# A change to a kernel

A Trainium2 kernel in raw Bass. Each change is traced through the code before it is run; then its result is given, and at the end why.

## The inputs

From the reference program:

~~~python
kernel_name = 'mk_gnn_resnorm_d4_gnn_r8_260f5a'
~~~

The reference program's inputs, by name, type and shape:

~~~text
x: float32 [1250, 512]
src: int32 [21250]
dst: int32 [21250]
edge_attr_4: float32 [21250, 4]
edge_attr_8: float32 [21250, 8]
L0_gnn_W_gat: float32 [512, 512]
L0_gnn_att_src: float32 [8, 64]
L0_gnn_att_dst: float32 [8, 64]
L0_gnn_gat_bias: float32 [512]
L0_gnn_bn_gamma: float32 [512]
L0_gnn_bn_beta: float32 [512]
L0_gnn_W_skip: float32 [512, 512]
L0_gnn_b_skip: float32 [512]
L1_gnn_W_up0: float32 [128, 128]
L1_gnn_W_up1: float32 [128, 128]
L1_gnn_W_mlp1: float32 [8, 64]
L1_gnn_W_mlp2: float32 [64, 64]
L1_gnn_W_mlp3: float32 [64, 64]
L1_gnn_W_mlp4: float32 [64, 512]
L1_gnn_W_out0: float32 [256, 128]
L1_gnn_W_out1: float32 [256, 128]
L2_gnn_W: float32 [512, 512]
L2_gnn_a: float32 [1024, 1]
L2_gnn_base_w: float32 [512, 512]
L2_gnn_spline_w: float32 [512, 512, 8]
L3_gnn_w: float32 [512, 1024]
~~~

## The kernel

This version passes the check below. Parts that the changes do not touch are left out, as marked.

~~~python
import numpy as np
import concourse.bass as bass
from concourse import mybir
from contextlib import ExitStack
N, D, E = 1250, 512, 21250
H, C = 8, 64
MUL, HID = 128, 64
NP, NB = 125, 10
KT = D // 128
EC = E // NP
GT = 4
GS = GT * 128
G = (E + NB * (GS - 1)) // GS
G += G % 2
RW = 16
R_DL, R_SRCF, R_SRCI, R_Y, R_F = 0, 1, 2, 4, 8
# ... lines 17 to 40 left out
NDG = G // 2
DGB = 4
# ... lines 43 to 48 left out
assert E // (EXACT + 1) <= MAXBIG
assert NB % WR == 0 and G % 4 == 0
HB = NB // 2
assert E + NDB * 127 <= NT * 128 and G % 4 == 0
assert NP * NB == N and NP * EC == E and ROUNDS * SB == EC and ROUNDS % 2 == 1
class Chain:
    def __init__(self, eng, sem):
        self.eng, self.sem, self.n, self.i, self.per, self.at = eng, sem, 0, None, 0, 0
    def link(self, ins):
        ins.then_inc(self.sem, 1)
        self.at += 1
        if self.i is None:
# ... lines 61 to 64 left out
    def trail(self, ins):
        ins.then_inc(self.sem, 1)
        self.at += 1
        self.eng.wait_ge(self.sem, (0 if self.i is None else self.i * self.per) + (self.n + self.at - 1))
    def enter(self, i, per):
        self.i, self.per, self.at = i, per, 0
    def leave(self, times):
        assert self.at == self.per, (self.at, self.per)
        self.n += times * self.per
        self.i, self.at = None, 0
def build(nc, a, out):
# ... lines 76 to 83 left out
    with ctx:
# ... lines 85 to 88 left out
        def sem(name):
            return ctx.enter_context(nc.semaphore(name))
# ... lines 91 to 95 left out
        h3_rows = dram("h3_rows", (G // 2, 128, GS))
# ... lines 97 to 115 left out
        ident = sb("ident", [128, 128])
# ... lines 117 to 136 left out
        def at(off, shape, dt=f32):
            size = int(np.prod(shape[1:]))
            words = size if dt in (f32, f32r, i32, u32) else (size + 1) // 2
            assert off + words <= ARENA
            v = arena[:shape[0], off:off + words]
            if dt != f32:
                v = v.bitcast(dt)
            if len(shape) == 3:
                v = v.rearrange("p (a b) -> p a b", a=shape[1])
            if len(shape) == 4:
                v = v.rearrange("p (a b c) -> p a b c", a=shape[1], b=shape[2])
            return v
        PS = ctx.enter_context(nc.psum_tensor("PS", [128, 8, 512], f32))
# ... lines 150 to 164 left out
        assert o[0] <= 12000
# ... lines 166 to 170 left out
        h_sb = at(23120, [NP, NB, D])
# ... lines 172 to 184 left out
        uv = sb("uv", [NP, NB, 2 * H])
# ... lines 186 to 205 left out
        rec_sb = at(9300, [128, NDG, 2 * GT * RW])
        cnt_ev = at(28300, [NP, 3, HALF], u16)
        nomask = at(13000, [NP, NB, N], bf16)
        as_b = at(1020, [NP, 2, N])
        junk = at(3580, [NP, 2, N], bf16)
        uvrow_sb = at(28300, [2 * H, N])
        UV = at(0, [NP, 2, 2, N])
        wt = at(5000, [NP, WR, N])
        OT = at(13000, [128, KT, N])
        hs = at(19300, [NP, NB, 3 * C])
        rrow = at(21400, [128, N])
        drow = at(28300, [128, N])
        dcol = sb("dcol", [NP, 2, NB])
# ... lines 219 to 224 stand in the diff
        bst1 = sb("bst1", [128, KT, 5, 6])
        mv1 = sb("mv1", [128, KT, 2])
        scl1 = sb("scl1", [128, KT])
        shf1 = sb("shf1", [128, KT])
        acc = at(0, [128, NDB * 256])
        ring = at(10240, [128, 2 * GT, D])
        xT1 = at(14336, [128, KT, N])
        xup_st = at(19500, [NP, 2, D])
        prod = at(14336, [128, 4, 8 * MUL])
        sel4 = at(18944, [128, 4, 4 * DB])
        eq4 = at(22700, [128, 2, 4 * DB])
        h3 = at(23530, [128, 2, GS])
# ... lines 237 to 289 left out
        s_cntt_ps = sem("s_cntt_ps")
        s_cols_cp = sem("s_cols_cp")
        s_cols_ps = sem("s_cols_ps")
        s_const0 = sem("s_const0")
        s_consts = sem("s_consts")
        s_cslot_ok = sem("s_cslot_ok")
        s_dst_in = sem("s_dst_in")
        s_den_io = sem("s_den_io")
        s_den_ps = sem("s_den_ps")
        s_dve_chain = sem("s_dve_chain")
        s_e2_ok = sem("s_e2_ok")
        s_e_ok = sem("s_e_ok")
        s_empty_ok = sem("s_empty_ok")
        s_fin_ok = sem("s_fin_ok")
        s_h3_out2 = sem("s_h3_out2")
        s_h3_out3 = sem("s_h3_out3")
        s_ft_cp = sem("s_ft_cp")
        s_ft_ps = sem("s_ft_ps")
        s_gelu_ok = sem("s_gelu_ok")
        s_gidx_ok = sem("s_gidx_ok")
        s_gld_in0 = sem("s_gld_in0")
        s_gld_in1 = sem("s_gld_in1")
        s_gsum_ok = sem("s_gsum_ok")
        s_h3_in0 = sem("s_h3_in0")
        s_h3_in1 = sem("s_h3_in1")
        s_gc_ps = sem("s_gc_ps")
        s_h3_out0 = sem("s_h3_out0")
        s_h3_out1 = sem("s_h3_out1")
        s_h_cp = sem("s_h_cp")
        s_h_ps = sem("s_h_ps")
        s_head_free = sem("s_head_free")
        s_hid_ok = sem("s_hid_ok")
        s_hs_ok = sem("s_hs_ok")
# ... lines 323 to 328 left out
        s_mlp_done = sem("s_mlp_done")
# ... lines 330 to 379 left out
        s_uv2_in = sem("s_uv2_in")
# ... lines 381 to 384 left out
        s_uv_ok = sem("s_uv_ok")
        s_uvrow_ok = sem("s_uvrow_ok")
        s_uvt2_ps = sem("s_uvt2_ps")
# ... lines 388 to 410 left out
        s_y2_cp = sem("s_y2_cp")
        s_y3_cp = sem("s_y3_cp")
        s_y3_ps = sem("s_y3_ps")
        s_z_cp = sem("s_z_cp")
        s_zlo_ok = sem("s_zlo_ok")
        s_big_ok = sem("s_big_ok")
        s_big_ps = sem("s_big_ps")
        s_cntrow_out = sem("s_cntrow_out")
        s_zrow_out = sem("s_zrow_out")
        s_bigrow_in = sem("s_bigrow_in")
        s_z_ps = sem("s_z_ps")
        s_gath = [sem(f"s_gath{k}") for k in range(2 * GT)]
# ... lines 423 to 428 stand in the diff
        def fresh(m):
            return m % 2 == 1 and m + 1 < NM
        def products_in_order():
            yield from ((1, s) for s in range(4))
            for m in range(NM + 1):
                if m < NM:
                    yield from ((2, 2 * m + e) for e in (0, 0, 1, 1))
                if fresh(m):
                    yield from ((1, 2 * m + 2 + s) for s in range(4))
                if m >= 1:
                    yield from ((3, 2 * m - 2 + e) for e in (0, 0, 1, 1))
        def silus_in_order():
            yield from ((1, 0), (1, 1))
            for m in range(NM + 1):
                if m < NM:
                    yield 2, m
                if fresh(m):
                    yield 1, m + 1
                if m >= 1:
                    yield 3, m - 1
                if fresh(m):
# ... lines 450 to 455 stand in the diff
            return w.rearrange("(k p) n -> p k n", p=128)
        DEN_IO = 96 * (H // 2 - 1)
        def y2_bank(half, b):
            return (b + 6 + 5 * half) % 8
        def bass_row(v, p):
            return v.rearrange("(a n) -> a n", a=1).to_broadcast([p, v.shape[0]])
        @block.sync
        def _(sp):
            sp.dma_start(dsti, a["dst"].rearrange("(p e) -> p e", p=NP)).then_inc(s_dst_in, 16)
            sp.dma_start(srci, a["src"].rearrange("(p e) -> p e", p=NP)).then_inc(s_rec_in, 16)
            sp.dma_start(a4, a["edge_attr_4"].rearrange("(p e) k -> p e k", p=NP)).then_inc(s_rec_in, 16)
            sp.dma_start(a8, a["edge_attr_8"].rearrange("(p e) k -> p e k", p=NP)).then_inc(s_rec_in, 16)
            sp.dma_start(x_sb[:, HB:, :], a["x"].rearrange("(b p) n -> p b n", p=NP)[:, HB:, :]).then_inc(s_x_in1, 16)
            sp.wait_ge(s_wdiag_zero, 1)
            for q, name in enumerate(("L0_gnn_att_src", "L0_gnn_att_dst")):
                for h in range(H):
                    p0 = (h % 2) * C
                    sp.dma_start(att_d[p0:p0 + C, h // 2, q * H + h:q * H + h + 1], a[name][h:h + 1, :].rearrange("h c -> c h"))\
# ... lines 474 to 484 left out
                sp.dma_start(w_m2[q * HID:(q + 1) * HID, q * HID:(q + 1) * HID], a["L1_gnn_W_mlp2"]).then_inc(s_small_in, 16)
                sp.dma_start(w_m3[q * HID:(q + 1) * HID, q * HID:(q + 1) * HID], a["L1_gnn_W_mlp3"]).then_inc(s_small_in, 16)
            for q, name in enumerate(("L0_gnn_gat_bias", "L0_gnn_bn_gamma", "L0_gnn_bn_beta")):
                sp.dma_start(bnp[:, q, :], a[name]).then_inc(s_small_in, 16)
            sp.wait_ge(s_rows_cp, 3)
            sp.dma_start(as_rows, rows16).then_inc(s_rows_out, 16)
            sp.wait_ge(s_rows_out, 16)
            sp.wait_ge(s_max_stage, 1)
            def load_row(h):
                sp.dma_start(as_b[:, h % 2, :], as_rows[h:h + 1, :].to_broadcast([NP, N])).then_inc(s_asb_in0, 16)
            def hidden_out(n):
# ... lines 496 to 502 stand in the diff
                hidden_out(n)
            sp.wait_ge(s_uvrow_ok, 1)
            sp.dma_start(uv_rows, uvrow_sb).then_inc(s_rows_out, 16)
            sp.wait_ge(s_rows_out, 32)
            sp.wait_ge(s_uv_free, 2)
            for q in range(2):
                sp.dma_start(UV[:, 1, q, :], uv_rows[1 + q * H:2 + q * H, :].to_broadcast([NP, N])).then_inc(s_uv_in1, 16)
            with sp.Fori(0, H // 2 - 1) as i:
                for par in range(2):
                    sp.wait_ge(s_uv_free, i * 2 + (par + 3))
                    for q in range(2):
                        sp.dma_start(UV[:, par, q, :], uv_rows[bass.ds(i * 2 + (par + 2 + q * H), 1), :].to_broadcast([NP, N]))\
# ... lines 515 to 527 left out
            def load_recs(pair, par):
                sp.dma_start(gld[:, par, :], recs.rearrange("(p i t) k -> i p (t k)", i=NDG, t=TP)
# ... lines 530 to 577 left out
        def _(pool):
            pool.memset(upper[:], 1.0)
            pool.memset(ident[:], 0.0)
# ... lines 581 to 603 left out
            pool.affine_select(out=ident[:], in_=ident[:], compare_op=ALU.not_equal, fill=1.0, base=0,
# ... lines 605 to 614 left out
            for h in range(HROWS + 2, H):
                pool.wait_ge(s_asb_free, h + 1)
                pool.nop(nofuse=True)
                pool.dma_start(as_b[:, h % 2, :], as_rows[h:h + 1, :].to_broadcast([NP, N]))\
                    .then_inc(s_asb_in1 if h == HROWS + 2 else s_asb_in2, 16)
            pool.wait_ge(s_mlp_done, 1)
            pool.memset(hs[:, :, C:2 * C], 1.0).then_inc(s_hs1_ok, 1)
            with pool.Fori(0, H // 2 - 1) as i:
                pool.wait_ge(s_head_free, i * 2 + 4)
                pool.nop(nofuse=True)
                for q in range(2):
                    pool.dma_start(den_rows[bass.ds(i * 2 + q, 1), :], drow[q * C:q * C + 1, :]).then_inc(s_den_io, 16)
# ... lines 627 to 635 left out
                for q in range(2):
                    pool.dma_start(rrow[q * C:(q + 1) * C, :], rec_rows[bass.ds(i * 2 + q, 1), :].to_broadcast([C, N]))\
# ... lines 638 to 650 left out
            pool.dma_start(rrow[0:C, :], rec_rows[H - 2:H - 1, :].to_broadcast([C, N])).then_inc(s_den_io, 16)
# ... lines 652 to 684 left out
        def _(pe):
            t = nc.tensor
            def uv_transposes(src, nr, done, b0):
                for b in range(NB):
                    ins = t.transpose(PS[:nr, b0 + b // 4, (b % 4) * NP:(b % 4 + 1) * NP], src[:, b, 0:nr], ident[:NP, :NP])
# ... lines 690 to 707 left out
            def x_block(b):
# ... lines 709 to 712 left out
                for k in range(KT):
                    ins = t.transpose(PS[:, 4 + b % 2, k * 128:k * 128 + NP], x_sb[:, b, k * 128:(k + 1) * 128], ident[:NP, :NP])
# ... lines 715 to 721 left out
            def quad_rows(w, xt, q, bank, done):
                n0, n1 = q * 512, min(N, (q + 1) * 512)
                for k in range(KT):
                    ins = t.matmul(PS[32 * k:32 * k + 32, bank, 0:n1 - n0], w[:, k, :], xt[:, k, n0:n1], start=True, stop=True,
                                   tile_position=(0, 32 * k))
                ins.then_inc(done, 1)
            def row_part(q):
# ... lines 729 to 731 left out
                n0, n1 = q * 512, min(N, (q + 1) * 512)
                t.matmul(PS[:2 * H, 2 + q % 2, 0:n1 - n0], sel_r[:NP], rows4[:, n0:n1], start=True, stop=True).then_inc(s_rows_ps, 1)
            def w_transposed(c):
                if c >= 2:
                    pe.wait_ge(s_wa_cp, c - 1)
                for k in range(KT):
                    ins = t.transpose(PS[:, 2 + c % 2, k * 128:(k + 1) * 128], w_gat[:, k, c * 128:(c + 1) * 128], ident[:])
# ... lines 739 to 791 left out
            def count_pair(n):
# ... lines 793 to 797 left out
                for e in range(2):
                    for q, (n0, n1) in enumerate(((0, 512), (512, HALF))):
                        ins = t.matmul(PS[:NP, 2 * (n % 3) + q, 0:n1 - n0], oh_dst[:, n % (2 * WP), :, e],
                                       oh_src[:, 2 * (n % WP) + e, n0:n1], start=(e == 0), stop=(e == 1))
# ... lines 802 to 823 left out
            def max_rows(h):
                if h >= 2:
                    pe.wait_ge(s_asb_free, h + 1)
                for q in range(3):
                    n0, n1 = q * 512, min(N, (q + 1) * 512)
                    ins = t.matmul(PS[:NP, 3 * (h % 2) + q, 0:n1 - n0], ident[:2 * H, h:h + 1].to_broadcast([2 * H, NP]), rows16[:, n0:n1],
                                   start=True, stop=True)
                ins.then_inc(s_rows_ps, 1)
            def count_transposes(b, q):
# ... lines 833 to 836 left out
                for j in range(4 * q, min(NB, 4 * q + 4)):
                    o, c = PS[:NP, 6 + u % 2, (j % 4) * NP:(j % 4 + 1) * NP], cnt_f[:, b % 2, j * NP:(j + 1) * NP]
                    if j == b:
                        t.matmul(o, c, ident[:NP, :NP], start=True, stop=False)
                        ins = t.matmul(o, ident[:NP, :NP], ident[:NP, :NP], start=False, stop=True)
                    else:
                        ins = t.transpose(o, c, ident[:NP, :NP])
# ... lines 844 to 856 left out
            def feat_transposes(blk):
                if blk == 0:
                    pe.wait_ge(s_recs_clear, 16 * (NQ + 1))
                else:
                    pe.wait_ge(s_hid_ok, silu_no[1, blk * 2 - 1])
                if blk == 2:
                    pe.wait_ge(s_rec_ld1, 16)
                for d in range(width(blk)):
                    ins = t.transpose(PS[:, 0, d * 128:(d + 1) * 128], rec_sb[:, blk * DGB + d, :], ident[:])
# ... lines 866 to 872 left out
            def layer2(m):
                pe.wait_ge(s_hid_ok, max(silu_no[1, m], silu_no[2, m - 1] if m else 0))
                w = width(m // 2) * 128
                for e in range(2):
                    for q in range(2):
                        r, o = HID * q, HID * (q ^ e)
                        t.matmul(PS[o:o + HID, 4 + e, 0:w], w_m2[r:r + HID, r:r + HID], hid1[r:r + HID, (2 * m + e) % 4, 0:w],
                                 start=True, stop=True, tile_position=(r, o)).then_inc(s_mlp_ps, 1)
            def layer3(m):
                pe.wait_ge(s_hid_ok, max(silu_no[2, m], silu_no[3, m - 1] if m else 0))
                w = width(m // 2) * 128
                for e in range(2):
                    for q in range(2):
# ... lines 886 to 891 stand in the diff
                if m < NM:
                    layer2(m)
                    if m % 2 == 0 and m + 2 < NM:
                        feat_transposes(m // 2 + 1)
                    if fresh(m):
# ... lines 897 to 912 stand in the diff
            def den_columns():
                pe.wait_ge(s_head_free, H + 2)
                for b in range(NB):
                    ins = t.matmul(PS[:NP, 7, b:b + 1], drow[C:C + 1, b * NP:(b + 1) * NP], ones[C:C + 1, 0:1],
                                   start=True, stop=True, tile_position=(C, 0))
                ins.then_inc(s_den_ps, 1)
            def rec_rows():
                pe.wait_ge(s_rrow_ok, H // 2 + 1)
                for b in range(NB):
                    ins = t.matmul(PS[C:2 * C, b // 4, (b % 4) * NP:(b % 4 + 1) * NP],
                                   rcol[:, 1, b:b + 1].to_broadcast([NP, C]), ident[:NP, :NP], start=True, stop=True,
                                   tile_position=(0, C))
                ins.then_inc(s_den_ps, 1)
            def products_of_head(i, par):
                pe.wait_ge(s_hs_ok, i * 2 + (par + 1))
                pe.wait_ge(s_head_free, i * 2 + (par + 1))
                for sblk in range(NB):
                    pe.wait_ge(s_p_ok, i * (2 * NB) + (par * NB + sblk + 1))
                    for q in range(3):
                        n0, n1 = q * 512, min(N, (q + 1) * 512)
                        ins = t.matmul(PS[:, 3 * par + q, 0:n1 - n0], hs[:, sblk, par * C:par * C + 2 * C],
                                       wt[:, sblk % WR, n0:n1], start=(sblk == 0), stop=(sblk == NB - 1))
# ... lines 935 to 940 left out
            def back(b):
# ... lines 942 to 945 left out
                for k in range(KT):
                    ins = t.transpose(PS[:NP, 6 + b % 2, k * 128:(k + 1) * 128], OT[:, k, b * NP:(b + 1) * NP], ident[:])
                ins.then_inc(s_o_ps, 1)
            def x1_transposes(b):
# ... lines 950 to 952 left out
                for k in range(4):
                    src = x_sb[:, b, 0:MUL] if k == 0 else x_sb[:, b, MUL + k - 1:D:3]
                    ins = t.transpose(PS[:, 4 + b % 2, k * 128:k * 128 + NP], src, ident[:NP, :NP])
# ... lines 956 to 966 left out
            def w2_transposed(c):
                if c >= 1:
                    pe.wait_ge(s_wa_cp, KT + c + 1)
                for k in range(KT):
                    ins = t.transpose(PS[:, c % 2, k * 128:(k + 1) * 128], w_l2[:, k, c * 128:(c + 1) * 128], ident[:])
                ins.then_inc(s_wt_ps, 1)
            pe.wait_ge(s_gelu_ok, 1)
            for b in range(NB + 3):
                if b == 5:
                    pe.wait_ge(s_wl2_in, 32)
                    t.transpose(PS[:, 1, 0:2 * KT], a2r[:], ident[:2 * KT, :2 * KT]).then_inc(s_wt_ps, 1)
# ... lines 978 to 1030 left out
            def x2_transposes(b):
# ... lines 1032 to 1034 left out
                for k in range(KT):
                    ins = t.transpose(PS[:, 6 + b % 2, k * 128:k * 128 + NP], x_sb[:, b, k * 128:(k + 1) * 128], ident[:NP, :NP])
                ins.then_inc(s_xt_ps, 1)
            def msg_transposes(b):
                for h in range(2):
                    if b >= 2:
                        pe.wait_ge(s_mt_cp, 2 * (b - 2) + h + 1)
                    for k in range(4):
                        c0 = (4 * b + k) * 256 + h * 128
                        ins = t.transpose(PS[:, 2 * (b % 2) + h, k * 128:(k + 1) * 128], acc[:, c0:c0 + 128], ident[:])
# ... lines 1045 to 1068 left out
            for q in range(3):
                n0, n1 = q * 512, min(N, (q + 1) * 512)
                pe.wait_ge(s_r4_cp, 4 + q)
                t.matmul(PS[:NP, 3 + q, 0:n1 - n0], sel_r[:, 1:2].to_broadcast([128, NP]), rows4b[:, n0:n1], start=True, stop=True)\
# ... lines 1073 to 1076 left out
            def half_rows(hf):
                pe.wait_ge(s_uv2_ok, hf + 1)
                for q in range(2):
                    for j in range(HB):
                        ins = t.matmul(PS[:NP, 4 * hf + 2 * q + j // 4, (j % 4) * NP:(j % 4 + 1) * NP],
                                       uv[:, hf * HB + j, q:q + 1].to_broadcast([NP, NP]), ident[:NP, :NP], start=True, stop=True)
                        if j >= 3:
                            ins.then_inc(s_uvt2_ps, 1)
# ... lines 1085 to 1087 left out
            def agg_part(w, b0, k, c0=0, c1=N):
                for q in range(-(-(c1 - c0) // 512)):
                    n0, n1 = c0 + q * 512, min(c1, c0 + (q + 1) * 512)
                    ins = t.matmul(PS[:, b0 + q, 0:n1 - n0], w, P50[:, k, n0:n1], start=(k == 0), stop=(k == NB - 1))
# ... lines 1092 to 1094 left out
            for hf in range(2):
                pe.wait_ge(s_uv2_in, 6 + 4 * (hf + 1))
# ... lines 1097 to 1102 left out
            def column_sums():
                pe.wait_ge(s_l2_cp, 4)
                pe.wait_ge(s_psum_ok, NB - 1)
                for q in range(3):
                    n0, n1 = q * 512, min(N, (q + 1) * 512)
                    ins = t.matmul(PS[:, 5 + q, 0:n1 - n0], ones[:NP, 0:128], Psum[:, n0:n1], start=True, stop=True)
# ... lines 1109 to 1154 left out
            def x3_transposes(b):
# ... lines 1156 to 1158 left out
                for k in range(KT):
                    ins = t.transpose(PS[:, 1 + b % 2, k * 128:k * 128 + NP], x_sb[:, b, k * 128:(k + 1) * 128], ident[:NP, :NP])
# ... lines 1161 to 1216 left out
        def _(act):
# ... lines 1218 to 1223 left out
            def evac_T(dst, done, copied, banks, n0, layer, then):
                if layer:
                    ln_sqrt(layer, 0)
                for b in range(NB):
                    if layer and b + 1 < NB:
                        ln_sqrt(layer, b + 1)
                    act.wait_ge(done, n0 + b + 1)
                    A(dst[:, :, b * NP:(b + 1) * NP],
                      PS[:, banks[b % 2], :].rearrange("p (k n) -> p k n", k=KT)[:, :, 0:NP], ACT.Copy).then_inc(copied, 1)
# ... lines 1233 to 1236 left out
            def evac_uv(dst, nr, b0, ok, done):
                act.wait_ge(done, 1)
                for q in range(3):
                    n0, n1 = q * 4 * NP, min(N, (q + 1) * 4 * NP)
                    ins = A(dst[:, n0:n1], PS[:nr, b0 + q, 0:n1 - n0], ACT.Copy)
                ins.then_inc(ok, 1)
            def scale_lanes(j):
# ... lines 1244 to 1246 left out
                for n in range(SB):
                    r, e, c = (j % SBUFS) * PR + n // 2, n % 2, j * SB + n
                    ins = A(lane_dl[:, r, :, e], lane_oh[:, r, :, e], ACT.Copy, scale=dl1[:, c:c + 1])
                ins.then_inc(s_lane_cp, 1)
            def gat_out(b):
                act.wait_ge(s_h_ps, b + 1)
                A(h_sb[:, b, :], PS[:NP, 6 + b % 2, :], ACT.Copy).then_inc(s_h_cp, 1)
            def w_transposed(c):
                act.wait_ge(s_wt_ps, c + 1)
                A(wgT[:, c, :], PS[:, 2 + c % 2, :], ACT.Copy).then_inc(s_wa_cp, 1)
            for b in range(NB):
                act.wait_ge(s_xt_ps, b + 1)
                A(xT[:, :, b * NP:(b + 1) * NP],
                  PS[:, 4 + b % 2, :].rearrange("p (k n) -> p k n", k=KT)[:, :, 0:NP], ACT.Copy).then_inc(s_xt_cp, 1)
# ... lines 1261 to 1266 left out
            A(wa[:, :, 0:2 * H], PS[:, 2, 0:KT * 2 * H].rearrange("p (k n) -> p k n", k=KT), ACT.Copy).then_inc(s_wa_cp, 1)
            for b in range(HB, NB - 2):
                gat_out(b)
            def quad_out(q, bank):
                n0, n1 = q * 512, min(N, (q + 1) * 512)
                act.wait_ge(s_r4_ps, q + 1)
                A(rows4[:, n0:n1], PS[:NP, bank, 0:n1 - n0], ACT.Copy).then_inc(s_r4_cp, 1)
            def rows_out(q):
                n0, n1 = q * 512, min(N, (q + 1) * 512)
                act.wait_ge(s_rows_ps, q + 1)
                A(rows16[:, n0:n1], PS[:2 * H, 2 + q % 2, 0:n1 - n0], ACT.Copy).then_inc(s_rows_cp, 1)
# ... lines 1278 to 1291 left out
            def counts_out(n):
# ... lines 1293 to 1296 left out
                A(cnt_ev[:, n % 3, :], psv, ACT.Copy).then_inc(s_cnt_left, 1)
            def skip_out(b):
                act.wait_ge(s_skip_ps, b + 1)
                A(x_sb[:, b, :], PS[:NP, 6 + b % 2, :], ACT.Copy).then_inc(s_skip_cp, 1)
            for n in range(NPAIR):
                counts_out(n)
                if n == 1:
                    act.wait_ge(s_cols_ps, 1)
                    A(sc[:].rearrange("p b n -> p (b n)"), PS[:NP, 6, 0:NB * 2 * H], ACT.Copy).then_inc(s_cols_cp, 1)
# ... lines 1306 to 1308 left out
            def cast_counts(b):
                if b >= 2:
                    act.wait_ge(s_cntt_ps, 3 * (b - 1))
                A(cnt_f[:, b % 2, :], cd[:, b, :], ACT.Copy).then_inc(s_cntf_ok, 1)
            act.wait_ge(s_cnt_flushed, NPAIR)
            cast_counts(0)
            for b in range(NB):
                if b + 1 < NB:
                    cast_counts(b + 1)
                for q in range(3):
                    u, j0, j1 = 3 * b + q, 4 * q, min(NB, 4 * q + 4)
                    act.wait_ge(s_cntt_ps, u + 1)
                    A(cnt_s[:, j0:j1, b * NP:(b + 1) * NP],
                      PS[:NP, 6 + u % 2, 0:(j1 - j0) * NP].rearrange("p (j n) -> p j n", n=NP), ACT.Copy).then_inc(s_cnts_cp, 1)
# ... lines 1323 to 1325 left out
            act.dma_start(rec_sb[:, 0:2 * DGB, :], recs_by_lane[:, 0:2 * DGB, :]).then_inc(s_recs_clear, 16)
            act.dma_start(rec_sb[:, 2 * DGB:, :], recs_by_lane[:, 2 * DGB:, :]).then_inc(s_rec_ld1, 16)
            sc0 = 8.0 ** -0.5
            sc1 = SILU2 * float(HID) ** -0.5
            def feat_in(blk):
                act.wait_ge(s_ft_ps, blk + 1)
                if blk >= 2:
                    act.wait_ge(s_mlp_ps, mm_no[1, (blk - 2) * 4 + 3])
                w = width(blk) * 128
                A(fT[:, blk % 2, 0:w], PS[:, 0, 0:w], ACT.Copy).then_inc(s_ft_cp, 1)
            def silu1(m):
                w, s = width(m // 2) * 128, 2 * m % 4
                act.wait_ge(s_mlp_ps, max(mm_no[1, 2 * m + 1], mm_no[2, 2 * m - 3] if m >= 2 else 0))
                A(hid1[:, s:s + 2, 0:w], PS[:, s:s + 2, 0:w], ACT.Silu, scale=sc0).then_inc(s_hid_ok, 1)
            def silu2(m):
                w = width(m // 2) * 128
                act.wait_ge(s_mlp_ps, max(mm_no[2, 2 * m + 1], mm_no[3, 2 * m - 3] if m >= 2 else 0))
                A(hid2_of[m % 2][:, :, 0:w], PS[:, 4:6, 0:w], ACT.Silu, scale=sc1).then_inc(s_hid_ok, 1)
# ... lines 1344 to 1353 stand in the diff
            for m in range(NM + 1):
                if m < NM:
                    silu2(m)
                    if m % 2 == 0 and m + 2 < NM:
# ... lines 1358 to 1381 stand in the diff
                pv = PS[:, 3 * par:3 * par + 3, :].rearrange("p a n -> p (a n)")[:, 0:N]
                if par == 0:
                    act.wait_ge(s_norm_ok, i + 1)
                ins = A(drow[num:num + 1, :], pv[den:den + 1, :], ACT.Copy)
                if last:
                    ins.then_inc(s_head_free, 1)
                A(OT[num:num + C, bass.ds(i, 1), :].rearrange("p a n -> p (a n)"), pv[num:num + C, :], ACT.Copy)\
                    .then_inc(s_head_free, 1)
            h5 = h_sb.rearrange("p b (h c) -> p b h c", h=H)
            def next_features(h, par):
                act.wait_ge(s_pv_done, h * NB + WR)
                c0 = (1 - par) * 2 * C
                A(hs[:, :, c0:c0 + C], h5[:, :, bass.ds(h + 1, 1), :].rearrange("p b h c -> p b (h c)"), ACT.Copy)\
                    .then_inc(s_hs_ok, 1)
            def act_head(h, par, before, fill):
                for sblk in range(NB):
# ... lines 1398 to 1404 stand in the diff
                        next_features(h, par)
            act_head(0, 0, None, False)
            with act.Fori(0, H // 2 - 1) as i:
                act_head(i * 2 + 1, 1, (i * 2, i, 0), True)
                act_head(i * 2 + 2, 0, (i * 2 + 1, i, 1), True)
            act_head(H - 1, 1, (H - 2, H // 2 - 1, 0), False)
            evac_head(H - 1, H // 2 - 1, 1, True)
            def gelu(k, n0):
                o_k = OT[:, k, n0:n0 + N // 2]
                return A(o_k, o_k, ACT.Gelu, scale=scl1[:, k:k + 1], bias=shf1[:, k:k + 1])
            for part, ks in enumerate((range(KT - 1), range(KT - 1, KT))):
                k0, k1 = ks[0], ks[-1] + 1
# ... lines 1417 to 1425 left out
            def xup_out(b):
# ... lines 1427 to 1429 left out
                A(xup_st[:, b % 2, :], PS[:NP, 2 + b % 2, :], ACT.Copy, scale=float(MUL) ** -0.5).then_inc(s_xup_cp, 1)
                if b == 3:
                    act.wait_ge(s_wt_ps, KT + 2)
                    A(a2[:].rearrange("p q t -> p (q t)"), PS[:, 1, 0:2 * KT], ACT.Copy).then_inc(s_wa_cp, 1)
                if 4 <= b < 4 + KT:
                    act.wait_ge(s_wt_ps, KT + (b - 4) + 3)
                    A(w2T[:, b - 4, :], PS[:, b % 2, :], ACT.Copy).then_inc(s_wa_cp, 1)
            evac_T(xT1, s_xt_ps, s_xt_cp, (4, 5), NB, 1, xup_out)
            act.wait_ge(s_wt_ps, 2 * KT + 3)
            A(wa2[:, :, 0:2], PS[:, 5, 0:KT * 2].rearrange("p (k n) -> p k n", k=KT), ACT.Copy).then_inc(s_wa_cp, 1)
            act.wait_ge(s_w1_in, 16 * 6)
            A(w_o0[:, 1, :], w_o0[:, 1, :], ACT.Copy, scale=3.0 ** -0.5).then_inc(s_wo_ok, 1)
            def scaled_onehots(m, par, n, n4):
# ... lines 1443 to 1446 left out
                for y in range(4):
                    ins = A(sel4[:, s, y * DB:(y + 1) * DB], eq4[:, m // 4, s * DB:(s + 1) * DB], ACT.Copy,
                            scale=gslot[:, par, c + R_Y + y:c + R_Y + y + 1])
# ... lines 1450 to 1454 left out
            def x2_in(b):
                act.wait_ge(s_xt_ps, 2 * NB + b + 1)
                A(xT2[:, :, b * NP:(b + 1) * NP],
                  PS[:, 6 + b % 2, :].rearrange("p (k n) -> p k n", k=KT)[:, :, 0:NP], ACT.Copy).then_inc(s_xt_cp, 1)
            m5 = msgT.rearrange("p (h j) (b n) -> p h j b n", h=2, n=DB)
            def msg_in(b):
                for h in range(2):
                    act.wait_ge(s_mt_ps, 2 * b + h + 1)
                    A(m5[:, h, :, 4 * b:4 * b + 4, :].rearrange("p j b n -> p b j n"),
                      PS[:, 2 * (b % 2) + h, :].rearrange("p (b j n) -> p b j n", b=4, n=DB), ACT.Copy).then_inc(s_mt_cp, 1)
# ... lines 1465 to 1473 left out
            for q in range(3):
                n0, n1 = q * 512, min(N, (q + 1) * 512)
                act.wait_ge(s_r4_ps, 4 + q)
                A(rows4b[:, n0:n1], PS[:, q, 0:n1 - n0], ACT.Copy).then_inc(s_r4_cp, 1)
            for q in range(3):
                n0, n1 = q * 512, min(N, (q + 1) * 512)
                act.wait_ge(s_st_ps, q + 1)
                A(st_b[:, n0:n1], PS[:NP, 3 + q, 0:n1 - n0], ACT.Copy).then_inc(s_st_ok, 1)
            act.wait_ge(s_cols_ps, 2)
            A(sc[:, :, 0:2], PS[:NP, 6, 0:NB * 2].rearrange("p (b n) -> p b n", n=2), ACT.Copy).then_inc(s_cols_cp, 1)
            HW = HB * NP
            def half_rows(hf):
                for q in range(2):
                    for c in range(2):
                        n0, n1 = hf * HW + c * 4 * NP, hf * HW + min(HB, 4 * (c + 1)) * NP
                        act.wait_ge(s_uvt2_ps, 6 + 4 * hf + 2 * q + c + 1)
                        A(UV2[:, q, n0:n1], PS[:NP, 4 * hf + 2 * q + c, 0:n1 - n0], ACT.Copy).then_inc(s_uv2_in, 1)
# ... lines 1491 to 1498 left out
            for hf in range(2):
                for f in range(2):
                    b0 = 4 * hf + 2 * f
                    act.wait_ge(s_l2_agg, 2 * hf + f + 1)
                    A(aggT[:, f, hf * HW:(hf + 1) * HW], PS[:, b0:b0 + 2, :].rearrange("p a n -> p (a n)")[:, 0:HW], ACT.Copy)\
                        .then_inc(s_l2_cp, 1)
            act.wait_ge(s_l2_agg, 6)
            A(aggT[:, 2, :], PS[:, 0:3, :].rearrange("p a n -> p (a n)")[:, 0:N], ACT.Copy).then_inc(s_l2_cp, 1)
            def as3(v):
                return v.rearrange("p (k n) -> p k n", k=KT)
            for half in range(2):
                av = aggT[:, :, half * HW:(half + 1) * HW]
                if half == 0:
                    act.wait_ge(s_aggT_ok, KT - 1)
                    A(as3(silu_at[0])[:, 0:KT - 1, :], av[:, 0:KT - 1, :], ACT.Silu).then_inc(s_silu_ok, 1)
                    act.wait_ge(s_aggT_ok, KT)
                    A(as3(silu_at[0])[:, KT - 1, :], av[:, KT - 1, :], ACT.Silu).then_inc(s_silu_ok, 1)
                else:
                    act.wait_ge(s_aggT_ok, KT + 1)
                    A(as3(silu_at[1]), av, ACT.Silu).then_inc(s_silu_ok, 1)
                with act.Fori(0, NSPL // 2) as i:
                    for par in range(2):
                        act.wait_ge(s_cslot_ok, i * 2 + (8 * half + par + 1))
                        A(as3(sv), av, ACT.Abs, scale=KAPPA / STEP, bias=cslot[:, par:par + 1]).then_inc(s_sv_ok, 1)
# ... lines 1523 to 1526 left out
            def z_out(b):
                act.wait_ge(s_z_ps, b + 1)
                A(z_hi[:NP, b, :], PS[:NP, ZB[b % len(ZB)], :], ACT.Copy).then_inc(s_z_cp, 1)
            def kept_counts(k):
                A(cnt50[:NP, k, :], cnt_s[:, k, :], ACT.Copy, scale=keep[:, k:k + 1]).then_inc(s_p3_ok, 1)
# ... lines 1532 to 1534 left out
            def x3_in(b):
                act.wait_ge(s_xt_ps, 3 * NB + b + 1)
                A(xT3[:, :, b * NP:(b + 1) * NP],
                  PS[:, 1 + b % 2, :].rearrange("p (k n) -> p k n", k=KT)[:, :, 0:NP], ACT.Copy).then_inc(s_xt_cp, 1)
# ... lines 1539 to 1559 left out
            A(big_z[:], big_zrow, ACT.Copy).then_inc(s_z_cp, 1)
# ... lines 1561 to 1563 left out
        def _(dve):
# ... lines 1565 to 1600 left out
            link(v.tensor_copy(pair_e[:], base_e[:].unsqueeze(2).to_broadcast([NP, NDB, 2])))
# ... lines 1602 to 1604 left out
            link(v.tensor_tensor(as_pairs(val_s), as_pairs(cum_e), pair_e[:].unsqueeze(2).to_broadcast([NP, NDB, EC // 2, 2]),
# ... lines 1606 to 1644 left out
            link(v.tensor_copy(pair_k[:], base.unsqueeze(2).to_broadcast([NP, NBK, 2])))
            val_s = val_k.bitcast(i16)
            link(v.tensor_tensor(as_pairs(val_s), as_pairs(cum_k), pair_k[:].unsqueeze(2).to_broadcast([NP, NBK, EC // 2, 2]), ALU.add))
# ... lines 1648 to 1658 left out
            v.tensor_reduce(sel_r[:], ident[:].rearrange("p (k r) -> p r k", k=KT)[:, 0:2 * H, :], X, ALU.add)
            dve.wait_ge(s_recs_clear, 16 * NQ)
            for j in range(ROUNDS):
# ... lines 1662 to 1664 left out
                def of_pairs(vals, width):
                    return vals[:, j * SB:(j + 1) * SB].rearrange("p (a t) -> p a t", t=2).unsqueeze(2)\
                        .to_broadcast([NP, PR, width, 2])
                def numbers(width):
                    return iota2[:NP, 0:2 * width].rearrange("p (c t) -> p c t", t=2).unsqueeze(1).to_broadcast([NP, PR, width, 2])
# ... lines 1670 to 1677 left out
                if j == 10:
                    dve.wait_ge(s_small_in, 16 * NSM)
                    for k in range(KT):
                        d = w_skip[:, k, k * 128:(k + 1) * 128]
                        v.tensor_tensor(d, d, ident[:], ALU.add)
# ... lines 1683 to 1698 left out
            def dst_onehots(w):
                if w >= 2:
                    dve.wait_ge(s_cnt_ps, WP * (w - 1))
                v.tensor_tensor(oh_dst[:, w % 2 * WP:(w % 2 + 1) * WP],
                                iota2[:, 0:2 * NP].rearrange("p (c t) -> p c t", t=2).unsqueeze(1).to_broadcast([128, WP, NP, 2]),
                                srt_d[:, 2 * WP * w:2 * WP * (w + 1)].rearrange("p (a t) -> p a t", t=2).unsqueeze(2)
                                .to_broadcast([128, WP, NP, 2]), ALU.is_equal).then_inc(s_oha_ok, 1)
# ... lines 1706 to 1729 left out
            def make_mask(mk, cm, loops):
                link(v.tensor_scalar(mk, cm, 0.0, NEG, ALU.is_equal, ALU.mult))
                if loops:
                    for b in range(NB):
                        d = mk[:, b, b * NP:(b + 1) * NP]
                        ins = v.scalar_tensor_tensor(d, ident[:NP, :NP], 0.0, d, ALU.is_equal, ALU.mult)
# ... lines 1736 to 1738 left out
            dve.sem_inc(s_asb_free, 2)
            for h in range(H):
# ... lines 1741 to 1749 left out
                for b in range(NB):
                    (link if b == NB - 1 else ch.trail)(
                         v.tensor_tensor_reduce(out=junk[:, b % 2, :], in0=nomask[:, b, :], in1=row, scale=1.0,
                                                scalar=NEG, op0=ALU.add, op1=ALU.max, accum_out=mx1[:, b:b + 1]))
                v.tensor_copy(mxh[:, h, :], mx1[:]).then_inc(s_asb_free, 1)
                if h == 1:
                    dve.wait_ge(s_cnts_cp, 3 * NB)
                    dve.sem_inc(s_max_stage, 1)
                dve.wait_ge(s_asb_free, h + 3)
            def softmax_terms(nh, center, neigh, mxv, guard):
                mt = at(18200, [NP, NB * nh]) if nh > 1 else at(27000, [NP, NB])
                mt3 = mt.rearrange("p (b h) -> p b h", h=nh)
                link(v.tensor_tensor(mt3, mxv, center, ALU.add))
                link(v.scalar_tensor_tensor(mt, mt, SLOPE, mt, ALU.mult, ALU.max))
                link(v.tensor_tensor(uv[:, :, 0:nh], center, mt3, ALU.subtract))
                link(v.scalar_tensor_tensor(uv[:, :, nh:2 * nh], center, SLOPE, mt3, ALU.mult, ALU.subtract))
                v.tensor_scalar(sc8[:, 0:nh, :], neigh, 1.0 - SLOPE, None, ALU.mult)
                link(v.tensor_scalar(sc2[:, 0:nh, :], neigh, SLOPE, None, ALU.mult))
            softmax_terms(H, sc[:, :, H:2 * H], sc[:, :, 0:H].rearrange("p b h -> p h b"),
                          mxh[:].rearrange("p h b -> p b h"), False)
            dve.sem_inc(s_uv_ok, 1)
            dve.sem_inc(s_uv_free, 2)
            dve.sem_inc(s_head_free, 2)
# ... lines 1773 to 1779 stand in the diff
            def p_tile(dst, e, cm, ok):
                v.scalar_tensor_tensor(dst, e, 1.0, cm, ALU.min, ALU.mult).then_inc(ok, 1)
            def first_step(h, i, par, sblk):
                if sblk == 0:
                    v.tensor_copy(c8[:, par, :], sc8[:, bass.ds(h, 1), :].rearrange("p a b -> p (a b)"))
                    link(v.tensor_copy(c2[:, par, :], sc2[:, bass.ds(h, 1), :].rearrange("p a b -> p (a b)")))
                    dve.wait_ge(s_uv_in0 if par == 0 else s_uv_in1, i * 32 + 32)
                dve.wait_ge(s_pv_done, h * NB + (sblk + 1))
                t_tile(wt[:, sblk % WR, :], UV[:, par, 0, :], UV[:, par, 1, :], c8[:, par, sblk:sblk + 1], s_t_ok)
            def recip_columns(i):
                dve.wait_ge(s_den_io, i * 96 + 48)
# ... lines 1791 to 1801 left out
            def dve_head(h, i, par, last=False, rec=None):
                for sblk in range(NB):
                    if sblk + LEAD < NB:
                        first_step(h, i, par, sblk + LEAD)
                    elif not last:
                        first_step(h + 1, i + par, 1 - par, sblk + LEAD - NB)
                    dve.wait_ge(s_e_ok, h * NB + (sblk + 1))
                    p_tile(wt[:, sblk % WR, :], wt[:, sblk % WR, :], cnt_s[:, sblk, :], s_p_ok)
                    if sblk + LEAD == NB:
                        dve.wait_ge(s_t_ok, h * NB + NB)
                        dve.sem_inc(s_uv_free, 1)
                    if sblk == 5 and rec is not None:
                        recip_columns(rec)
                    if sblk == 8 and last:
                        last_reciprocals(0)
                    if sblk == NB - 1 and rec is not None:
# ... lines 1818 to 1823 stand in the diff
                ch.enter(i, 2)
                dve_head(i * 2 + 1, i, 1)
                dve_head(i * 2 + 2, i + 1, 0, rec=i)
            ch.leave(H // 2 - 1)
            dve_head(H - 1, H // 2 - 1, 1, last=True)
            def bn_part(k):
                for q in range(5):
                    ins = v.bn_stats(bst1[:, k, q, :], OT[:, k, q * (N // 5):(q + 1) * (N // 5)])
                return ins
            def bn_variance(k0, k1):
                for k in range(k0, k1):
                    ins = bn_part(k)
# ... lines 1836 to 1854 left out
            v.tensor_tensor(o_last[0:C, :], o_last[0:C, :], rrow[0:C, :], ALU.mult)
# ... lines 1856 to 1859 left out
            o_head = o_last[C:2 * C, :]
            v.tensor_tensor(o_head[:, 0:8 * NP].rearrange("p (a n) -> p a n", a=2), o_head[:, 0:8 * NP].rearrange("p (a n) -> p a n", a=2),
                            PS[C:2 * C, 0:2, 0:4 * NP], ALU.mult)
            v.tensor_tensor(o_head[:, 8 * NP:N], o_head[:, 8 * NP:N], PS[C:2 * C, 2, 0:2 * NP], ALU.mult).then_inc(s_norm_ok, 1)
# ... lines 1864 to 1869 left out
            def layernorm(layer, add, had=0):
                n0 = (layer - 1) * NB
                for b in range(NB + 1):
# ... lines 1873 to 1875 left out
                    if b >= 1:
                        dve.wait_ge(s_ln_sd, n0 + b)
# ... lines 1878 to 1880 left out
                dve.wait_ge(s_x_ok, n0 + NB)
# ... lines 1882 to 1887 left out
            for b in range(NB):
                d = cnt_s[:, b, b * NP:(b + 1) * NP]
                ins = v.tensor_tensor(d, d, ident[:NP, :NP], ALU.subtract)
# ... lines 1891 to 1893 left out
            dve.sem_inc(s_prod_ok, TP)
            dve.sem_inc(s_scat_done, 4)
            dve.sem_inc(s_sel_ok, 2 * TP)
            dve.sem_inc(s_gsum_ok, 4)
            def products(m, par, n, n_pair, n_gath):
# ... lines 1899 to 1901 left out
                if m % 4 == 0:
                    dve.wait_ge(s_sel_ok, n + (2 * TP - 4))
                    dl = gslot[:, par, :].rearrange("p (t k) -> p t k", k=RW)[:, m:m + 4, R_DL:R_DL + 1]
                    v.tensor_tensor(eq4[:, m // 4, :].rearrange("p (t n) -> p t n", t=4),
                                    iota_dst[:, 0:DB].unsqueeze(1).to_broadcast([128, 4, DB]),
                                    dl.to_broadcast([128, 4, DB]), ALU.is_equal).then_inc(s_eq_ok, 1)
# ... lines 1908 to 1912 left out
                v.tensor_tensor(pr[:, :, 0, :], w[:, 0:3:2, :], xg[:, 0:1, :].to_broadcast([128, 2, MUL]), ALU.mult)
                v.tensor_tensor(pr[:, :, 1:4, :], w[:, 1:4:2, :].unsqueeze(2).to_broadcast([128, 2, 3, MUL]),
                                xg[:, 1:4, :].unsqueeze(1).to_broadcast([128, 2, 3, MUL]), ALU.mult).then_inc(s_prod_ok, 1)
# ... lines 1916 to 1940 left out
            dve.sem_inc(s_acc_done, 1)
# ... lines 1942 to 1952 left out
            HW = HB * NP
            mt2 = at(27000, [NP, NB])
            def half_terms(hf):
                bs = slice(hf * HB, (hf + 1) * HB)
                for b in range(hf * HB, (hf + 1) * HB):
                    (link if b % HB in (0, HB - 1) else ch.trail)(
                         v.tensor_tensor_reduce(out=junk2[:, b % 2, :], in0=nomask2[:, b, :], in1=st_b, scale=1.0, scalar=NEG,
# ... lines 1960 to 1965 left out
                v.tensor_tensor(uv[:, bs, 0], sc[:, bs, 0], mt2[:, bs], ALU.subtract)
                link(v.scalar_tensor_tensor(uv[:, bs, 1], sc[:, bs, 0], SLOPE, mt2[:, bs], ALU.mult, ALU.subtract))
                dve.sem_inc(s_uv2_ok, 1)
# ... lines 1969 to 1972 left out
            dve.sem_inc(s_sp_free, 1)
# ... lines 1974 to 1978 left out
            for u in range(2 * NB + 1):
                if u % NB == 0 and u < 2 * NB:
                    dve.wait_ge(s_uv2_in, 10 + 4 * (u // NB))
# ... lines 1982 to 2051 left out
            def list_big():
# ... lines 2053 to 2058 left out
                link(v.tensor_tensor(bsel[:], bslot[:].unsqueeze(2).to_broadcast([NP, NB, MAXBIG]),
                                     iota_dst[:NP, 0:MAXBIG].unsqueeze(1).to_broadcast([NP, NB, MAXBIG]), ALU.is_equal))
                link(v.tensor_tensor(bsel[:], bsel[:], big[:].unsqueeze(2).to_broadcast([NP, NB, MAXBIG]), ALU.mult))
                link(v.tensor_tensor(bnode[:], bsel[:], node_no[:].unsqueeze(2).to_broadcast([NP, NB, MAXBIG]), ALU.mult))
                v.tensor_reduce(bred[:, 0, :], bnode[:].rearrange("p k r -> p r k"), X, ALU.add)
                link(v.tensor_reduce(bred[:, 1, :], bsel[:].rearrange("p k r -> p r k"), X, ALU.add))
                v.tensor_copy(blist[:].rearrange("p q (g r) -> p q g r", g=4)[:, :, :, 0:MAXBIG],
                              bred[:].unsqueeze(2).to_broadcast([NP, 2, 4, MAXBIG])).then_inc(s_big_ok, 1)
# ... lines 2067 to 2108 left out
_INS = ("x", "src", "dst", "edge_attr_4", "edge_attr_8", "L0_gnn_W_gat", "L0_gnn_att_src", "L0_gnn_att_dst",
# ... lines 2110 to 2134 left out
~~~

## The check

Each version is built for the chip and then run in the instruction-level simulator with its race detector on. The run must end, and the outputs must be finite and agree with the reference within bounds. A version can fail by a data race, a semaphore race, a deadlock, NaN or inf, wrong values, a read of memory that it has not written, or a refusal by the build. The simulator fills memory that was never written with NaN and refuses most reads of bytes that still belong to an earlier tile.

## Change 1, to the kernel above

~~~diff
--- before.py
+++ after.py
@@ -219,6 +219,7 @@
         rcol = sb("rcol", [NP, 2, NB])
         fT = at(6110, [128, 2, GS])
         hid1, hid3 = at(19300, [128, 4, GS]), at(7140, [128, 4, GS])
+        hid3_end = at(13000, [128, 4, GS // 2])
         hid2_of = (at(21348, [128, 2, GS]), at(28300, [128, 2, GS]))
         w_m1, w_m2, w_m3 = sb("w_m1", [128, 128]), sb("w_m2", [128, 128]), sb("w_m3", [128, 128])
         bnp = sb("bnp", [128, 3, KT])
@@ -423,6 +424,7 @@
         s_h3_out = [s_h3_out0, s_h3_out1, s_h3_out2, s_h3_out3]
         block = ctx.enter_context(nc.Block())
         NCH = -(-NDG // DGB) * 4
+        assert NDG % DGB == DGB // 2
         def width(blk):
             return min(DGB, NDG - blk * DGB)
         NM = NCH // 2
@@ -450,6 +452,8 @@
                     yield 1, m + 2
         mm_no = {key: k + 1 for k, key in enumerate(products_in_order())}
         silu_no = {key: k + 1 for k, key in enumerate(silus_in_order())}
+        def hid3_of(m):
+            return hid3_end if m >= NM - 2 else hid3
         def hid2(n):
             return hid2_of[n // 2 % 2][:, n % 2, :]
         def kview(w):
@@ -496,7 +500,7 @@
                 sp.wait_ge(s_hid_ok, silu_no[3, n // 2])
                 d0, nd = n // 4 * DGB, width(n // 4)
                 sp.dma_start(h3_rows[d0:d0 + nd, :, n % 4 * 128:(n % 4 + 1) * 128].rearrange("d p n -> p d n"),
-                             hid3[:, n % 4, 0:nd * 128].rearrange("p (d n) -> p d n", d=nd)).then_inc(s_h3_out[n % 4], 16)
+                             hid3_of(n // 2)[:, n % 4, 0:nd * 128].rearrange("p (d n) -> p d n", d=nd)).then_inc(s_h3_out[n % 4], 16)
             load_row(HROWS)
             load_row(HROWS + 1)
             for n in range(NCH):
@@ -886,6 +890,12 @@
                         r, o = HID * q, HID * (q ^ e)
                         t.matmul(PS[o:o + HID, 6 + e, 0:w], w_m3[r:r + HID, r:r + HID], hid2(2 * m + e)[r:r + HID, 0:w],
                                  start=True, stop=True, tile_position=(r, o)).then_inc(s_mlp_ps, 1)
+            def row_products(q, col):
+                for b in range(NB):
+                    ins = t.transpose(PS[:NP, 3 * q + b // 4, (b % 4) * NP:(b % 4 + 1) * NP],
+                                      uv[:, b, col:col + 1].to_broadcast([NP, NP]), ident[:NP, :NP])
+                    if b % 4 == 3 or b == NB - 1:
+                        ins.then_inc(s_uvt2_ps, 1)
             feat_transposes(0)
             layer1(0)
             for m in range(NM + 1):
@@ -897,16 +907,13 @@
                         layer1(m // 2 + 1)
                 if m >= 1:
                     layer3(m - 1)
-            def row_products(q, col):
-                for b in range(NB):
-                    ins = t.matmul(PS[:NP, 3 * q + b // 4, (b % 4) * NP:(b % 4 + 1) * NP],
-                                   uv[:, b, col:col + 1].to_broadcast([NP, NP]), ident[:NP, :NP], start=True, stop=True)
-                    if b % 4 == 3 or b == NB - 1:
-                        ins.then_inc(s_uvt2_ps, 1)
-            pe.wait_ge(s_uv_ok, 1)
-            for q in range(2):
-                row_products(q, q * H)
+                if m == NM - 1:
+                    pe.wait_ge(s_uv_ok, 1)
+                    row_products(0, 0)
+                    pe.wait_ge(s_hid_ok, silu_no[2, NM - 1])
+                    row_products(1, H)
             pe.wait_ge(s_uv2_in, 6)
+            pe.wait_ge(s_hid_ok, silu_no[3, NM - 1])
             uv_transposes(uv, 2 * H, s_uvt_ps, 5)
             pe.wait_ge(s_uvrow_ok, 1)
             pe.wait_ge(s_hs1_ok, 1)
@@ -1344,10 +1351,18 @@
             def silu3(m):
                 w, s = width(m // 2) * 128, 2 * m % 4
                 act.wait_ge(s_mlp_ps, mm_no[3, 2 * m + 1])
-                if m >= 2:
+                if 2 <= m < NM - 2:
                     act.wait_ge(s_h3_out[s], 16 * (m // 2))
                     act.wait_ge(s_h3_out[s + 1], 16 * (m // 2))
-                A(hid3[:, s:s + 2, 0:w], PS[:, 6:8, 0:w], ACT.Silu, scale=sc1).then_inc(s_hid_ok, 1)
+                A(hid3_of(m)[:, s:s + 2, 0:w], PS[:, 6:8, 0:w], ACT.Silu, scale=sc1).then_inc(s_hid_ok, 1)
+            def rows_in(dst, q, n):
+                for c in range(3):
+                    n0, n1 = c * 4 * NP, min(N, (c + 1) * 4 * NP)
+                    act.wait_ge(s_uvt2_ps, n + 3 * q + c + 1)
+                    A(dst[:, q, n0:n1], PS[:NP, 3 * q + c, 0:n1 - n0], ACT.Copy).then_inc(s_uv2_in, 1)
+            def first_features(par):
+                A(hs[:, :, par * 2 * C:par * 2 * C + C], h_sb.rearrange("p b (h c) -> p b h c", h=H)[:, :, par, :], ACT.Copy)\
+                    .then_inc(s_hs_ok, 1)
             feat_in(0)
             silu1(0)
             silu1(1)
@@ -1358,24 +1373,14 @@
                         feat_in(m // 2 + 1)
                 if fresh(m):
                     silu1(m + 1)
+                if m >= NM - 1:
+                    rows_in(UV[:, 0, :, :], m - (NM - 1), 0)
                 if m >= 1:
                     silu3(m - 1)
                 if fresh(m):
                     silu1(m + 2)
-            def rows_in(dst, n):
-                for q in range(2):
-                    for c in range(3):
-                        n0, n1 = c * 4 * NP, min(N, (c + 1) * 4 * NP)
-                        act.wait_ge(s_uvt2_ps, n + 3 * q + c + 1)
-                        A(dst[:, q, n0:n1], PS[:NP, 3 * q + c, 0:n1 - n0], ACT.Copy).then_inc(s_uv2_in, 1)
-            for par in range(2):
-                A(hs[:, :, par * 2 * C:par * 2 * C + C], h_sb.rearrange("p b (h c) -> p b h c", h=H)[:, :, par, :], ACT.Copy)\
-                    .then_inc(s_hs_ok, 1)
+            act.sem_inc(s_mlp_done, 1)
             A(expw[:], epsc[0:1, 0:1], ACT.Exp, scale=0.0)
-            rows_in(UV[:, 0, :, :], 0)
-            for q in range(4):
-                act.wait_ge(s_h3_out[q], 16 * (NCH // 4))
-            act.sem_inc(s_mlp_done, 2)
             def evac_head(h, i, par, last=False):
                 act.wait_ge(s_pv_done, h * NB + (NB + WR))
                 num, den = par * C, C - par * C
@@ -1398,7 +1403,12 @@
                     act.wait_ge(s_t_ok, h * NB + (sblk + 1))
                     A(wt[:, sblk % WR, :], wt[:, sblk % WR, :], ACT.Exp, bias=c2[:, par, sblk:sblk + 1]).then_inc(s_e_ok, 1)
                     if sblk == 0 and before is None:
+                        first_features(0)
                         evac_uv(uvrow_sb, 2 * H, 5, s_uvrow_ok, s_uvt_ps)
+                    if sblk == 3 and before is None:
+                        first_features(1)
+                        for q in range(4):
+                            act.wait_ge(s_h3_out[q], 16 * (NCH // 4))
                     if sblk == 2 and before is not None:
                         evac_head(*before)
                     if sblk == 4 and fill:
@@ -1773,7 +1783,6 @@
             dve.sem_inc(s_norm_ok, 1)
             dve.sem_inc(s_pv_done, WR)
             dve.wait_ge(s_uv2_in, 6)
-            dve.wait_ge(s_mlp_done, 1)
             dve.sem_inc(s_uv_in0, 32)
             def t_tile(dst, U, V, cc, ok):
                 v.scalar_tensor_tensor(dst, U, cc, V, ALU.add, ALU.max).then_inc(ok, 1)
@@ -1818,6 +1827,9 @@
                         dve.wait_ge(s_den_io, rec * 96 + 96)
                         normalise(rec)
             for sblk in range(LEAD):
+                if sblk == 1:
+                    for q in range(4):
+                        dve.wait_ge(s_h3_out[q], 16 * (NM - 2) // 2)
                 first_step(0, 0, 0, sblk)
             dve_head(0, 0, 0)
             with dve.Fori(0, H // 2 - 1) as i:
~~~

### Trace

1. Hunks in order.
- `hid3_end = at(13000, [128, 4, GS // 2])`: new arena view, 1024 words.
- An assert on `NDG % DGB`.
- `hid3_of(m)` gives `hid3_end` when m >= NM - 2.
- SP `hidden_out`: the store source becomes `hid3_of(n // 2)`, semaphores `s_h3_out[n % 4]`.
- PE `row_products`: now transposes, banks 3q..3q+2, `s_uvt2_ps`. It is called inside the loop at m == NM-1, with new waits on `s_hid_ok`.
- ACT `silu3`: its slot wait is limited to `2 <= m < NM - 2`. `rows_in` is split by q and placed inside the loop. `first_features` moves into head 0. `s_mlp_done` gets 1 instead of 2.
- ACT head 0: features at sblk 0 and 3, and the `s_h3_out` waits at sblk 3.
- DVE: `wait_ge(s_mlp_done, 1)` is removed, and `s_h3_out[q]` waits are added before `first_step` sblk 1.

2. Constants. (21250 + 10·511)//512 = 51, made even: G = 52. NDG = 26, NCH = 28, NM = 14, width(6) = 2. The assert reads 26 % 4 = 2 == 2 and holds. The last block has w = 256 = GS//2, so `hid3_end[:, s:s+2, 0:256]` is in bounds. It is used by m = 12, 13, that is n = 24..27.

3. Does `hid3_end` (words 13000..14024) hit live data? `nomask` is at 13000..19250 and DVE reads it through the max loop. `rec_sb` ends at 12628. `silu3(12)` runs in ACT's trip m = 13, after `rows_in(..., 0, 0)`, which waits `s_uvt2_ps` 1..3. PE produces those after `pe.wait_ge(s_uv_ok, 1)`, and DVE gives `s_uv_ok` after the max loop and `softmax_terms`. The write therefore follows the mask reads. `OT`, also at 13000, is first written by `evac_head` in head 1, after ACT's wait for 16·7 = 112 in head 0 at sblk 3. That closes the other end.

4. PSUM for `row_products(0, 0)`: banks 0..2. Products 1 use banks 0..3. The last `silu1(13)` comes in trip 11 (`fresh(11)`), and `layer2(13)` waits for `silu_no[1, 13]`. The banks are free. `row_products(1, H)` takes banks 3..5. Banks 4 and 5 are read by `silu2(13)`, closed by the wait on `silu_no[2, NM - 1]`. `uv_transposes(..., 5)` takes banks 5..7. Banks 6 and 7 are read by `silu3(13)`, closed by the new wait on `silu_no[3, NM - 1]`, and bank 5 by `s_uv2_in` 6.

5. Is the transpose legal and equal? The input is a column of `uv` broadcast to [125, 125] fp32, the identity is 125 by 125, and the output is fp32 PSUM. out[i, j] = uv[j], as the old product gave. Each output starts at bank column (b % 4)·125 and ends by 500, inside a bank.

6. Can the engines block one another? ACT m = 13: `silu2(13)`, rows q = 0, `silu3(12)`. PE m = 13: `layer2(13)`, `layer3(12)` (needs silu2(12)), `s_uv_ok`, rows 0, wait for silu2(13), rows 1. ACT m = 14: rows q = 1, then `silu3(13)`, which needs PE's `layer3(13)` in trip 14. `s_uv_ok` depends on DVE, whose row loads come from SP before the hidden stores and from Pool. No cycle appears in the printed lines.

7. Arena for `UV[:, 0]`, words 0..2500, written in trip 13: `as_b` (1020..3520) overlaps. Its DVE reads precede `s_uv_ok`, so this is ordered. `hs` (19300..21220) overlaps `hid1`. `first_features` and Pool's memset both follow `act.sem_inc(s_mlp_done, 1)`, after `silu3(13)`, which needs `layer3(13)` and hence all PE reads of `hid1`. `uvrow_sb` overlaps the second `hid2`. It is written after `s_uvt_ps`, later on PE than `layer3(13)`. The printed waiter of `s_mlp_done` needs only 1.

8. DVE's early start. `wt` slots are 1250 words from 5000. Slot 0 (5000..6250) touches `fT` at 6110..6250, whose last PE reads precede the rows' increments. Slot 1 (6250..7500) touches `hid3` from 7140, which the SP stores read. The protection is
`dve.wait_ge(s_h3_out[q], 16 * (NM - 2) // 2)` = 96, meaning six stores per semaphore: n = q, 4+q, ..., 20+q. The seventh store, n = 24+q, reads `hid3_end` and increments the same semaphore.

9. Can the seventh store supply increments before the sixth is complete? Walk q = 0. n = 16 is the fifth, and `silu3(10)` waits for 16·5 = 80 before rewriting slot 0. n = 20 is issued after `silu3(10)`. `silu3(12)` used to wait for 96 here. It now skips that, since 12 < NM - 2 = 12 is false. SP issues n = 24 after only `sp.wait_ge(s_hid_ok, silu_no[3, 12])`, and no wait on `s_h3_out0` stands between. Stores n = 20 and n = 24 can both be in flight.

10. Is issue order on SP's queue enough? The Trainium skill's DMA page says completion is not FIFO per issuing engine, and that when two DMAs in flight share a semaphore, the wait for the first can be met by the second's engine increments. A value of 96 can thus be 80 plus part of store six and part of store seven.

11. Is DVE's wait perhaps placed before store seven is issued? DVE first passes `dve.wait_ge(s_uv2_in, 6)`. The sixth increment comes in ACT's trip 14, after `silu3(12)` in trip 13. So stores 24 and 25 are already permitted when DVE reaches the wait. For q = 2, 3, `silu3(13)` follows shortly and likewise waits on nothing about store six. Nothing orders the seventh increments after this wait. The wait for 96 is ambiguous on all four semaphores. If met early, `t_tile` into slot 1 would overwrite `hid3` under a store, a data race following from the same cause.

12. ACT's later wait for 112 is the full total and is sound. The earlier silu waits (m = 2..11) each precede the issue of the next store and are sound. Lines 1398 to 1404 are partly unprinted but do not bear on this.

13. Weighing. Memory, banks and progress close on the printed waits. The remaining fault is the partial wait for 96 on semaphores whose seventh DMA may be in flight with the sixth. It needs no unusual schedule for a detector, since the order is absent. Values would probably come out right, because store six usually lands long before. The forecast is a semaphore race on `s_h3_out`, met at DVE's new wait. The resulting overwrite of `hid3` ranks second.

Verdict before the run: it fails with a semaphore race (chance of passing: 14 in 100).

### Result

The version failed with a semaphore race.

~~~text
SemaphoreRace: DVE (I-8882) waits for semaphore $141 s_h3_out0 >= 96, which can be met by SP (I-148) (incremented it to 96) and also by SP (I-156) (incremented it to 112): on hardware the wait may pass after either.
~~~

## Trying a fix

Step 9 found it: on s_h3_out0, I-148 is store n = 20, reaching 96, and I-156 is n = 24, reaching 112. SP must order each seventh store behind its semaphore's sixth; one wait in `hidden_out` covers all four and keeps DVE's early start.

~~~diff
--- before.py
+++ after.py
@@ -499,4 +499,6 @@
             def hidden_out(n):
                 sp.wait_ge(s_hid_ok, silu_no[3, n // 2])
+                if n >= NCH - 4:
+                    sp.wait_ge(s_h3_out[n % 4], 16 * (n // 4))
                 d0, nd = n // 4 * DGB, width(n // 4)
                 sp.dma_start(h3_rows[d0:d0 + nd, :, n % 4 * 128:(n % 4 + 1) * 128].rearrange("d p n -> p d n"),
~~~

For n = 24..27 SP now waits for 96 on the same semaphore, so increments towards 112 follow those that DVE's wait counts, and its 96 means six landed stores. The totals stay 112, and SP waits only on stores already issued, so no cycle arises. What remains is a second fault behind this one: the early write to `wt`, the moved `first_features`, or an unprinted user of these words or of `s_mlp_done`. Chance of passing: 83 in 100.

The patched version passed the check.

The pass confirms the repair in the simulator; the patched version was not run on a chip. It cures the fault: each seventh store is issued only after its semaphore's six earlier stores have landed. SP gives up the overlap of sixth and seventh stores on one semaphore, and later SP work queues behind that wait, while DVE's early start stays. The risks named in the forecast did not show.

## Why change 1 failed

The deciding rule, from the message and the Trainium skill's DMA page, is that with two DMAs in flight on one semaphore the later one's engine increments can fill the earlier one's count. Before the change, `silu3(12)` held back the seventh store and DVE waited on `s_mlp_done`. A chip could be harmed: DVE's tile could overwrite `hid3` from word 7140 while store n = 20 still reads it (not run).

The trace in hindsight. The forecast was right. Steps 9 to 11 decided it. Two details are false. Step 7 says that `UV[:, 0]` (words 0..2500) is written in trip 13, but only its q = 0 half is; ACT writes the q = 1 half in trip 14, as step 6 lists. The ordering after `s_uv_ok` holds for both halves. Step 12 calls lines 1398 to 1404 partly unprinted, but the diff prints all seven of them; its conclusion does not depend on that. The result settles the doubt of step 9 for `s_h3_out0`; the message names none of the other three semaphores, where the same reasoning applies. The overwrite of `hid3`, ranked second, is the consequence of an early wait; in the patched version the count of 96 can come only from the six earlier stores. Step 6 leaned partly on printed lines around left-out ones for the absence of a cycle, and the patched version, which ends even with one more wait on SP, supports it.

To carry over. When a change drops the wait that held back a later DMA on a shared semaphore, check every wait for less than the total, whether kept or added by the change: it holds only if the later DMA's increments are ordered after that wait, or after the increments that it counts. Making the issuing engine wait for the smaller count before it issues the later DMA supplies that order.
